# Two residual layers: group normalisation, then 3x3 convolution, on eight images

A Trainium2 kernel in raw Bass, and a series of changes to it. Each change is traced through the code, then its result is given.

The kernel runs eight windows, each one layer on one pair of images, and each window takes 86 units of image rows: 85 full units of twelve rows and one last unit. The scalar engine loads `x_tile` through a ring of four slots and evicts PSUM into `out_tile`, the tensor engine convolves, Pool stores results and fills pad columns and the first halo, and the vector engine gathers statistics and makes the next window's weights. Layer 0 results go to `mid` in DRAM, and layer 1 windows read them back. In layer 1, partitions 0 to 15 of a slot are copied from the slot before it (first halo, every unit but the first) and partitions 96 to 111 from partitions 32 to 47 of the same slot (second halo, every unit but the last). Explicit semaphores with running counts order all of this across engines.

## The inputs

The reference program's inputs, by name, type and shape:

~~~text
x: float32 [8, 8, 1024, 1024]
L0_conv_weight: float32 [8, 8, 3, 3]
L0_conv_bias: float32 [8]
L1_conv_weight: float32 [8, 8, 3, 3]
L1_conv_bias: float32 [8]
~~~

## The kernel

This version passes the check below.

~~~python
from contextlib import ExitStack
import concourse.bass as bass
from concourse import mybir
F32 = mybir.dt.float32
ALU = mybir.AluOpType
ACT = mybir.ActivationFunctionType
AX_X = mybir.AxisListType.X
P = 128
HALF = P // 2
CH = 8
IMAGES = 8
SIDE = 1024
GROUPS = 4
GROUP_CH = CH // GROUPS
GROUP_SIZE = GROUP_CH * SIDE * SIDE
ROWS = P // CH
EPS = 1e-5
BANK = 512
KW = 3
ROWS_IN = 8
ROWS_OUT = 6
BANDS = 2
UNIT_ROWS = BANDS * ROWS_OUT
UNITS = SIDE // UNIT_ROWS
LAST = UNITS
STEPS = UNITS + 1
LAST_ROW = UNITS * UNIT_ROWS
LAST_ROWS = SIDE - LAST_ROW
LAST_MID = LAST_ROWS - 1
LAST_IN = SIDE - ROWS_IN
PAIRS = IMAGES // 2
BOTH = 2 * GROUPS
RING = 4
HEAD = 5
TRIPS = 15
TAIL = HEAD + TRIPS * RING
VALID = 16
OUT_ROWS = BANDS * ROWS_OUT * CH
STAT_ROWS = 256
X_TRIPS = TRIPS + 1
STATS = 2 * CH * SIDE // STAT_ROWS
STAT_SLOTS = 4
STAT_PARTS = STAT_ROWS * SIDE // P // BANK
PER_GROUP = STATS * STAT_PARTS // BOTH
PAIR = 2 * CH
COLS1 = VALID + CH * ROWS_OUT + VALID
INNER, TOP, BOTTOM = range(3)
FIRST, SECOND, LAST_BAND = range(3)
BLOCKS0 = (((8, 0, 1), (16, 1, 2), (32, 5, 2), (48, 3, 2)),
           ((0, 5, 2), (16, 1, 2), (32, 3, 2)),
           ((16, 5, 2), (48, 7, 1)))
PLACES = ((0, 8, 16, 24, 48, 56, 32, 40), (32, 40, 16, 24, 48, 56, 0, 8))
TAKEN_IN = (range(ROWS_IN), range(1, ROWS_IN), range(LAST_ROWS + 1))
MID_PARTS = 80
assert LAST_ROWS == 4 and TAIL <= UNITS - 18
class Window:
    def __init__(self, w, layer, pair, x_pair=None, x_each=0, x_first=0):
        self.w, self.layer, self.pair = w, layer, pair
        self.parity = w % 2
        self.image = 2 * pair
        self.x_pair, self.x_each, self.x_first = x_pair, x_each, x_first
WINDOWS = (Window(0, 0, 0, 1, 4, 0), Window(1, 0, 1, 2, 2, 0), Window(2, 1, 0, 2, 2, STATS // 2),
           Window(3, 0, 2, 3, 2, 0), Window(4, 1, 1, 3, 2, STATS // 2), Window(5, 0, 3),
           Window(6, 1, 2), Window(7, 1, 3))
def same_layer_before(win):
    return sum(v.layer == win.layer for v in WINDOWS[:win.w])
def x_tiles_before(win):
    return STATS + X_TRIPS * sum(v.x_each for v in WINDOWS[:win.w])
def x_uses_before(win, s):
    return STATS // STAT_SLOTS + X_TRIPS * sum(s < v.x_each for v in WINDOWS[:win.w])
def x_slot(win, j):
    if not win.x_each or j % (RING // win.x_each):
        return None
    return j * win.x_each // RING
class Unit:
    def __init__(self, win, b, k=0):
        self.win, self.b, self.k = win, b, k
        self.last = b == LAST
        self.n = k * RING + b
        self.kind = BOTTOM if self.last else TOP if isinstance(self.n, int) and b == 0 else INNER
        self.bank = b % 2
        at = win.w * STEPS + b
        self.slot, self.turn = at % RING, k + at // RING
        self.count = k * RING + at
        self.layer_count = k * RING + (same_layer_before(win) * STEPS + b)
        at = win.w * UNITS + b
        self.out_slot = RING if self.last else at % RING
        self.out_turn = k + at // RING
    def before(self, d):
        at = self.win.w * STEPS + self.b - d
        if at < 0:
            return None
        w, b = divmod(at, STEPS)
        return Unit(WINDOWS[w], b, self.k) if w == self.win.w else Unit(WINDOWS[w], b)
    def after(self, d):
        w, b = divmod(self.win.w * STEPS + self.b + d, STEPS)
        if w == len(WINDOWS):
            return None
        return Unit(WINDOWS[w], b, self.k) if w == self.win.w else Unit(WINDOWS[w], b)
    def out_before(self):
        if self.last:
            return Unit(WINDOWS[self.win.w - 1], LAST) if self.win.w else None
        at = self.win.w * UNITS + self.b - RING
        if at < 0:
            return None
        w, b = divmod(at, UNITS)
        return Unit(WINDOWS[w], b, self.k) if w == self.win.w else Unit(WINDOWS[w], b)
def last_stores(w):
    return sum(2 if v.layer == 0 else LAST_ROWS for v in WINDOWS[:w])
def in_order(engine, win, step):
    for b in range(HEAD):
        step(Unit(win, b), None)
    with engine.Fori(0, TRIPS) as k:
        for j in range(RING):
            step(Unit(win, HEAD + j, k), (j, k))
    for b in range(TAIL, STEPS):
        step(Unit(win, b), None)
def conv_preact_blocks(nc: bass.Bass, x: bass.AP, taps: bass.AP, bias_in: bass.AP,
                       group_sums: bass.AP, out: bass.AP):
    mid = nc.dram_tensor("mid_dram", (IMAGES, SIDE * CH, SIDE), F32).ap()
    x_rows = x.rearrange("n c h w -> (n c h) w")
    with ExitStack() as ctx:
        def sb(name, shape, dt=F32):
            return ctx.enter_context(nc.sbuf_tensor(name, shape, dt))
        def sem(name):
            return ctx.enter_context(nc.semaphore(name))
        x_tile = sb("x_tile", [P, RING, BANDS, SIDE + 2])
        out_tile = sb("out_tile", [P, RING + 1, 2, SIDE])
        stat_tile = sb("stat_tile", [P, STAT_SLOTS, STAT_PARTS * BANK])
        rows0 = sb("rows0", [P, KW + 1, HALF])
        band0 = sb("band0", [P, KW + 1, 3, HALF])
        rows1 = sb("rows1", [P, 3, KW, HALF])
        band1 = sb("band1", [P, 3, KW, COLS1])
        ident1 = sb("ident1", [P, COLS1])
        same_group = sb("same_group", [P, P])
        bias_col = sb("bias_col", [P, 2])
        one = sb("one", [P, HALF])
        own_group = sb("own_group", [P, 2, 2, BOTH])
        mid_group = sb("mid_group", [P, 3, GROUPS])
        average = sb("average", [P, P])
        wts0 = sb("wts0", [P, 2, KW, 3, HALF])
        wts1 = sb("wts1", [P, 2, 2, 3, KW, COLS1])
        bias0 = sb("bias0", [P, 2, 2, 2])
        bias1 = sb("bias1", [P, 2, 3])
        unused = sb("unused", [P, BANK])
        pad = sb("pad", [P, 2, BANDS, 2])
        ones = sb("ones", [P, BANDS, 2])
        bn_x = sb("bn_x", [P, STATS * STAT_PARTS, 6])
        bn_mid = sb("bn_mid", [P, 2, 2, STEPS * 2, 6])
        mv_x = sb("mv_x", [P, BOTH, 2])
        mv_mid = sb("mv_mid", [P, 3, 2, 2])
        share = sb("share", [P, 3, BOTH])
        mean = sb("mean", [P, BOTH])
        shift = sb("shift", [P, 3, BOTH])
        var = sb("var", [P, BOTH])
        root = sb("root", [P, BOTH])
        rstd = sb("rstd", [P, BOTH])
        newton = sb("newton", [P, BOTH])
        picked = sb("picked", [P, 2, 2, BOTH])
        own_mean = sb("own_mean", [P, 2])
        own_rstd = sb("own_rstd", [P, 2])
        taken = sb("taken", [P, 2])
        conv = ctx.enter_context(nc.psum_tensor("conv", [P, 2, 2, SIDE], F32))
        setup_loaded = sem("setup_loaded")
        SETUP = 16 * (3 * ROWS_IN + sum(len(rows) for rows in TAKEN_IN) + 2)
        bands_zeroed = sem("bands_zeroed")
        constants = sem("constants")
        CONSTANTS = 1 + 2 * (1 + ROWS_OUT) + 5 + 4 * 3
        x_loaded = [sem(f"x_loaded{s}") for s in range(RING)]
        stored = [sem(f"stored{s}") for s in range(RING)]
        stored_last = sem("stored_last")
        stat_loaded = [sem(f"stat_loaded{s}") for s in range(STAT_SLOTS)]
        stat_used = sem("stat_used")
        edge_loaded = sem("edge_loaded")
        first_halo, second_halo = sem("first_halo"), sem("second_halo")
        unit_begun, results_seen = sem("unit_begun"), sem("results_seen")
        conv_done = sem("conv_done")
        evicted_a = sem("evicted_a")
        evicted_v = sem("evicted_v")
        mid_taken = sem("mid_taken")
        mean_share, mean_summed, mean_read = sem("mean_share"), sem("mean_summed"), sem("mean_read")
        var_share, var_summed, var_read = sem("var_share"), sem("var_summed"), sem("var_read")
        root_done = sem("root_done")
        pad_known, pads_written = sem("pad_known"), sem("pads_written")
        taken_known, bias_summed = sem("taken_known"), sem("bias_summed")
        wts_ready = sem("wts_ready")
        chain = sem("chain")
        def row_in(unit, band):
            return LAST_IN if unit.last else unit.n * UNIT_ROWS + ROWS_OUT * band
        def halos_through(unit):
            return same_layer_before(unit.win) * UNITS + unit.n
        AGGREGATE, MEAN, VAR, ROOT, WEIGHTS = (TAIL + RING + d for d in (0, 5, 6, 8, 10))
        BIAS = WEIGHTS + 2
        block = ctx.enter_context(nc.Block())
        @block.sync
        def _(sp):
            def load_stat(pair, t, s, used=None):
                if used is not None:
                    sp.wait_ge(stat_used, used)
                sp.dma_start(stat_tile[:, s],
                             x_rows[bass.ds(t * STAT_ROWS + pair * (2 * CH * SIDE), STAT_ROWS), :]
                             .rearrange("(p a) w -> p (a w)", p=P)).then_inc(stat_loaded[s], 16)
            def window(win):
                def step(unit, in_loop):
                    if not in_loop and unit.b == HEAD - 1:
                        for s in range(win.x_each):
                            load_stat(win.x_pair, win.x_first + s, s,
                                      x_tiles_before(win) + s + 1 - win.x_each)
                    if in_loop and x_slot(win, in_loop[0]) is not None:
                        j, k = in_loop
                        s = x_slot(win, j)
                        load_stat(win.x_pair, k * win.x_each + (win.x_first + s + win.x_each), s,
                                  k * win.x_each + (x_tiles_before(win) + s + 1))
                in_order(sp, win, step)
            for s in range(STAT_SLOTS):
                load_stat(0, s, s)
            with sp.Fori(1, STATS // STAT_SLOTS) as k:
                for s in range(STAT_SLOTS):
                    load_stat(0, k * STAT_SLOTS + s, s, k * STAT_SLOTS + (s + 1 - STAT_SLOTS))
            for win in WINDOWS:
                window(win)
            for s in range(RING):
                sp.wait_ge(stored[s], 32 * len(range(s, len(WINDOWS) * UNITS, RING)))
            sp.wait_ge(stored_last, 16 * last_stores(len(WINDOWS)))
        @block.gpsimd
        def _(pool):
            pool.memset(rows0[:, KW, :], 0.0)
            pool.memset(ident1[:, :], 0.0)
            pool.memset(own_group[:, :, :, :], 0.0)
            pool.memset(mid_group[:, :, :], 0.0)
            pool.memset(average[:, :], 1.0 / P)
            pool.memset(one[:, :], 1.0).then_inc(constants, 1)
            made = [1]
            def alone(instruction):
                made[0] += 1
                instruction.then_inc(constants, 1)
                pool.wait_ge(constants, made[0])
            pool.wait_ge(constants, 1)
            for i in range(2):
                half = slice(HALF * i, HALF * (i + 1))
                alone(pool.affine_select(
                    rows0[half, KW].rearrange("p (t c) -> p t c", c=CH),
                    one[half, :].rearrange("p (t c) -> p t c", c=CH),
                    [[-1, ROWS_IN], [-ROWS_IN, CH]], ALU.is_equal, 0.0, 0, 1))
                for row in range(1, ROWS_OUT + 1):
                    alone(pool.affine_select(
                        ident1[half, VALID + row - 1:VALID + CH * ROWS_OUT:ROWS_OUT],
                        one[half, 0:CH], [[-1, CH]], ALU.is_equal, 0.0, -PLACES[i][row], 1))
            alone(pool.affine_select(own_group[:, 0, 0], one[:, 0:BOTH], [[-2 * ROWS_IN, BOTH]],
                                     ALU.is_ge, 0.0, 0, 1))
            alone(pool.affine_select(own_group[:, 0, 0], own_group[:, 0, 0], [[2 * ROWS_IN, BOTH]],
                                     ALU.is_ge, 0.0, 2 * ROWS_IN - 1, -1))
            alone(pool.tensor_copy(own_group[:, 0, 1], own_group[:, 0, 0]))
            pool.wait_ge(setup_loaded, SETUP)
            for i in range(2):
                alone(pool.tensor_scalar(own_group[:, 1, i, GROUPS * i:GROUPS * (i + 1)],
                                         same_group[:, 0:CH:GROUP_CH],
                                         float(ROWS * GROUP_CH), 0.0, ALU.mult, ALU.add))
            for region, steps, start, end, first, below in (
                    (0, UNITS, 0, P, VALID, VALID + OUT_ROWS),
                    (1, 1, 0, HALF // 2, PAIR, 2 * PAIR),
                    (1, 1, HALF // 2, HALF, PAIR, PAIR + CH),
                    (2, 1, 0, HALF // 2, CH, 2 * CH)):
                part = mid_group[start:end, region]
                alone(pool.tensor_scalar(part, same_group[start:end, 0:CH:GROUP_CH],
                                         float(ROWS * GROUP_CH * P * steps * SIDE / GROUP_SIZE),
                                         0.0, ALU.mult, ALU.add))
                alone(pool.affine_select(part, part, [[0, GROUPS]], ALU.is_ge, 0.0, -first, 1))
                alone(pool.affine_select(part, part, [[0, GROUPS]], ALU.is_ge, 0.0, below - 1, -1))
            def wait_for_result(unit):
                pool.wait_ge(evicted_a, unit.count + 1)
                pool.sem_inc(results_seen)
                if unit.win.layer == 1:
                    pool.wait_ge(evicted_v, unit.layer_count + 1)
                    pool.sem_inc(results_seen)
            def store(unit):
                win, slot = unit.win, unit.out_slot
                if unit.last and win.layer == 0:
                    both = mid[win.image:win.image + 2].rearrange("n r w -> r n w")
                    first = CH + UNITS * OUT_ROWS
                    for at, part, rows in ((0, PAIR, PAIR), (PAIR, 3 * PAIR, CH)):
                        pool.dma_start(both[first + at:first + at + rows],
                                       out_tile[part:part + rows, slot, :]).then_inc(stored_last, 16)
                    return
                if win.layer == 0:
                    extra = CH if isinstance(unit.n, int) and unit.n == 0 else 0
                    for i in range(2):
                        pool.dma_start(mid[win.image + i, bass.ds(unit.n * OUT_ROWS + (CH - extra),
                                                                  OUT_ROWS + extra), :],
                                       out_tile[VALID - extra:VALID + OUT_ROWS, slot, i]) \
                            .then_inc(stored[slot], 16)
                    return
                pair = out[win.image:win.image + 2].rearrange("n c r w -> (n c) r w")
                if unit.last:
                    for r in range(LAST_ROWS):
                        pool.dma_start(pair[:, LAST_ROW + r, :],
                                       out_tile[VALID + r:VALID + OUT_ROWS:ROWS_OUT, slot, 0]) \
                          .then_inc(stored_last, 16)
                    return
                for band in range(BANDS):
                    row = unit.n * UNIT_ROWS + band * ROWS_OUT
                    pool.dma_start(pair[:, bass.ds(row, ROWS_OUT), :],
                                   out_tile[VALID:VALID + OUT_ROWS, slot, band]) \
                        .then_inc(stored[slot], 16)
            pads = [0]
            def write_pads(unit):
                pads[0] += 1
                earlier = unit.before(RING)
                if earlier is not None:
                    pool.wait_ge(conv_done, earlier.count + 1)
                pool.tensor_copy(x_tile[:, unit.slot, :, 0:SIDE + 2:SIDE + 1],
                                 pad[:, unit.win.parity]).then_inc(pads_written, 1)
            def copy_first_halo(unit):
                earlier = unit.before(1)
                pool.wait_ge(x_loaded[earlier.slot], (earlier.turn + 1) * 32)
                pool.sem_inc(results_seen)
                pool.wait_ge(pads_written, pads[0])
                pool.tensor_copy(x_tile[0:PAIR, unit.slot, :, 1:SIDE + 1],
                                 x_tile[HALF:HALF + PAIR, earlier.slot, :, 1:SIDE + 1]) \
                    .then_inc(first_halo, 1)
            pool.wait_ge(pad_known, 1)
            for b in range(RING):
                write_pads(Unit(WINDOWS[0], b))
            for win in WINDOWS:
                def step(unit, in_loop):
                    wait_for_result(unit)
                    store(unit)
                    following = unit.after(RING)
                    if following is not None and following.b < RING and not in_loop \
                            and following.win is not win:
                        if following.b == 0:
                            pool.wait_ge(pad_known, following.win.w + 1)
                        if win.layer == 1:
                            halo = unit if unit.last else unit.after(1)
                            pool.wait_ge(first_halo, halos_through(halo))
                        write_pads(following)
                    following = unit.after(2)
                    if following is not None and following.win.layer == 1 and following.b:
                        copy_first_halo(following)
                in_order(pool, win, step)
        @block.scalar
        def _(act):
            act.dma_start(bias_col[:, :], bias_in).then_inc(setup_loaded, 16)
            act.dma_start(same_group[:, :], group_sums[:, 0, :]).then_inc(setup_loaded, 16)
            act.wait_ge(bands_zeroed, 1)
            for r in range(ROWS_IN):
                lo, hi = max(r - 1, 0), min(r + 2, ROWS_IN)
                columns = slice(CH * (lo - r + 1), CH * (hi - r + 1))
                for i in range(2):
                    act.dma_start(rows0[HALF * i + r:HALF * (i + 1):ROWS_IN, 0:KW,
                                        CH * lo:CH * hi],
                                  taps[0, :, :, columns]).then_inc(setup_loaded, 16)
                for i, kind in ((0, INNER), (0, TOP), (0, BOTTOM), (1, INNER)):
                    if r in TAKEN_IN[kind]:
                        place = HALF * i + PLACES[i][r]
                        act.dma_start(rows1[place:place + CH, kind, :, CH * lo:CH * hi],
                                      taps[1, :, :, columns]).then_inc(setup_loaded, 16)
            def evict(unit):
                win, slot, bank = unit.win, unit.out_slot, unit.bank
                act.wait_ge(conv_done, unit.count + 1)
                earlier = unit.out_before()
                if earlier is not None:
                    if unit.last:
                        act.wait_ge(stored_last, 16 * last_stores(win.w))
                    else:
                        act.wait_ge(stored[slot], unit.out_turn * 32)
                    if earlier.win.layer == 0:
                        act.wait_ge(mid_taken, earlier.layer_count + 1)
                if win.layer == 0:
                    parts = HALF if unit.last else P
                    for i in range(2):
                        last = act.activation(out_tile[0:parts, slot, i], conv[0:parts, bank, i],
                                              ACT.Identity,
                                              bias=bias0[0:parts, win.parity, int(unit.last),
                                                         i:i + 1])
                else:
                    last = act.activation(out_tile[:, slot, 0], conv[:, bank, 0], ACT.Identity,
                                          bias=bias1[:, win.parity, unit.kind:unit.kind + 1])
                last.then_inc(evicted_a, 1)
            def load(unit):
                win, slot = unit.win, unit.slot
                if win.layer == 0 and not unit.last:
                    for band in range(BANDS):
                        rows = x[win.image:win.image + 2, :, bass.ds(row_in(unit, band), ROWS_IN), :]
                        act.dma_start(x_tile[:, slot, band, 1:SIDE + 1],
                                      rows.rearrange("n c r w -> (n c) r w")) \
                            .then_inc(x_loaded[slot], 16)
                    return
                if win.layer == 0:
                    for i in range(2):
                        act.dma_start(x_tile[HALF * i:HALF * (i + 1), slot, 0, 1:SIDE + 1],
                                      x[win.image + i, :, LAST_IN:SIDE, :]) \
                            .then_inc(x_loaded[slot], 16)
                    return
                def load_rows(part, first, rows, done):
                    both = mid[win.image:win.image + 2, bass.ds(first, rows), :]
                    act.dma_start(x_tile[part:part + rows, slot, :, 1:SIDE + 1],
                                  both.rearrange("n r w -> r n w")).then_inc(done, 16)
                first = unit.n * OUT_ROWS + CH
                if unit.last:
                    load_rows(PAIR, first, PAIR, x_loaded[slot])
                    load_rows(3 * PAIR, first + PAIR, CH, x_loaded[slot])
                    return
                if unit.kind == TOP:
                    load_rows(CH, 0, CH, edge_loaded)
                load_rows(VALID, first, MID_PARTS, x_loaded[slot])
                load_rows(P - PAIR, first + MID_PARTS, PAIR, x_loaded[slot])
            def copy_second_halo(unit):
                act.wait_ge(x_loaded[unit.slot], (unit.turn + 1) * 32)
                act.activation(x_tile[HALF + HALF // 2:HALF + HALF // 2 + PAIR, unit.slot, :,
                                      1:SIDE + 1],
                               x_tile[HALF // 2:HALF // 2 + PAIR, unit.slot, :, 1:SIDE + 1],
                               ACT.Identity).then_inc(second_halo, 1)
            def wait_for_mid(win):
                done = next(v.w for v in WINDOWS if v.layer == 0 and v.pair == win.pair) + 1
                for s in range(RING):
                    act.wait_ge(stored[s], 32 * len(range(s, done * UNITS, RING)))
                act.wait_ge(stored_last, 16 * last_stores(done))
            def take_root(n):
                act.wait_ge(var_read, n + 1)
                act.activation(root[:, :], var[:, :], ACT.Sqrt).then_inc(root_done, 1)
            for b in range(RING):
                load(Unit(WINDOWS[0], b))
            take_root(0)
            for win in WINDOWS:
                act.wait_ge(wts_ready, win.w + 1)
                def step(unit, in_loop):
                    if not in_loop and unit.b == ROOT and win.w + 1 < len(WINDOWS):
                        take_root(win.w + 1)
                    evict(unit)
                    following = unit.after(RING)
                    if following is not None:
                        if following.b == 0 and following.win.layer == 1:
                            wait_for_mid(following.win)
                        neighbour = unit.after(1)
                        if win.layer == 1 and neighbour is not None and neighbour.win is win:
                            act.wait_ge(first_halo, halos_through(neighbour))
                        load(following)
                    following = unit.after(2)
                    if following is not None and following.win.layer == 1 and not following.last:
                        copy_second_halo(following)
                in_order(act, win, step)
        @block.tensor
        def _(pe):
            def mean_sum(n, bank):
                pe.wait_ge(mean_share, n + 1)
                regions = 1 if WINDOWS[n].layer == 0 else 3
                for region in range(regions):
                    last = nc.tensor.matmul(conv[:, bank, 1, BANK:BANK + BOTH], average[:, :],
                                            share[:, region], start=(region == 0),
                                            stop=(region == regions - 1))
                last.then_inc(mean_summed, 1)
            def var_sum(n, bank):
                pe.wait_ge(var_share, n + 1)
                regions = 1 if WINDOWS[n].layer == 0 else 3
                for region in range(regions):
                    last = nc.tensor.matmul(conv[:, bank, 1, BANK:BANK + BOTH], average[:, :],
                                            share[:, region], start=(region == 0),
                                            stop=(region == regions - 1))
                last.then_inc(var_summed, 1)
            def own(i):
                return slice(VALID * i, VALID * i + HALF)
            def bias_sum(n, bank):
                pe.wait_ge(taken_known, n + 1)
                if WINDOWS[n].layer == 0:
                    for kind, band, layout in ((0, 0, FIRST), (0, 1, SECOND), (1, 0, LAST_BAND)):
                        for i in range(2):
                            half = slice(HALF * i, HALF * (i + 1))
                            to = conv[HALF * band:HALF * (band + 1), bank, i,
                                      BANK + kind:BANK + kind + 1]
                            for kw in range(KW):
                                last = nc.tensor.matmul(to, band0[half, kw, layout],
                                                        taken[half, 0:1], start=(kw == 0),
                                                        stop=(kw == KW - 1))
                else:
                    for kind in range(3):
                        for i in range(2):
                            to = conv[HALF * i:HALF * (i + 1), bank, 0,
                                      BANK + kind:BANK + kind + 1]
                            for kw in range(KW):
                                nc.tensor.matmul(to, band1[0:HALF, kind, kw, own(i)],
                                                 taken[0:HALF, i:i + 1], start=(kw == 0), stop=False)
                            last = nc.tensor.matmul(to, ident1[0:HALF, own(i)],
                                                    bias_col[0:HALF, 1:2], start=False, stop=True)
                last.then_inc(bias_summed, 1)
            def wait_for_bank(earlier):
                pe.wait_ge(evicted_a, earlier.count + 1)
                if earlier.win.layer == 1:
                    pe.wait_ge(evicted_v, earlier.layer_count + 1)
            def convolve(unit, read=None):
                win, slot, bank = unit.win, unit.slot, unit.bank
                pe.wait_ge(x_loaded[slot], (unit.turn + 1) * 32)
                if win.layer == 1:
                    if unit.kind == TOP:
                        pe.wait_ge(edge_loaded, 16 * (same_layer_before(win) + 1))
                    else:
                        pe.wait_ge(first_halo, halos_through(unit))
                    if not unit.last:
                        pe.wait_ge(second_halo, halos_through(unit) + 1)
                if isinstance(unit.n, int) and unit.n < RING:
                    pe.wait_ge(pads_written, win.w * RING + unit.n + 1)
                pe.sem_inc(unit_begun)
                for c in range(0, SIDE, BANK):
                    if c and read is not None:
                        pe.wait_ge(*read)
                    for kw in range(KW):
                        for half in range(1 if unit.last and win.layer else 2):
                            for middle in range(1 if unit.last and not win.layer else 2):
                                if win.layer == 0:
                                    i, band = half, middle
                                    weights = wts0[HALF * i:HALF * (i + 1), win.parity, kw,
                                                   LAST_BAND if unit.last else band]
                                    to = conv[HALF * band:HALF * (band + 1), bank, i, c:c + BANK]
                                else:
                                    band, i = half, middle
                                    weights = wts1[HALF * band:HALF * (band + 1), win.parity, i,
                                                   INNER if band else unit.kind, kw, own(i)]
                                    to = conv[HALF * i:HALF * (i + 1), bank, band, c:c + BANK]
                                last = nc.tensor.matmul(
                                    to, weights,
                                    x_tile[HALF * half:HALF * (half + 1), slot, middle,
                                           c + kw:c + kw + BANK],
                                    start=(kw == 0), stop=(kw == KW - 1))
                last.then_inc(conv_done, 1)
            pe.wait_ge(setup_loaded, SETUP)
            pe.wait_ge(constants, CONSTANTS)
            mean_sum(0, 0)
            var_sum(0, 1)
            bias_sum(0, 0)
            for win in WINDOWS:
                pe.wait_ge(wts_ready, win.w + 1)
                def step(unit, in_loop):
                    earlier = unit.before(2)
                    if earlier is not None:
                        wait_for_bank(earlier)
                    read = None
                    if not in_loop and win.w + 1 < len(WINDOWS):
                        if unit.b == MEAN:
                            mean_sum(win.w + 1, unit.bank)
                            read = mean_read, win.w + 2
                        if unit.b == VAR:
                            var_sum(win.w + 1, unit.bank)
                            read = var_read, win.w + 2
                        if unit.b == BIAS:
                            bias_sum(win.w + 1, unit.bank)
                            read = wts_ready, win.w + 2
                    convolve(unit, read)
                in_order(pe, win, step)
        @block.vector
        def _(dve):
            steps = [0]
            def after_all(instruction):
                steps[0] += 1
                return instruction.then_inc(chain, 1)
            def wait_for_all():
                dve.wait_ge(chain, steps[0])
            def take_x(t, s):
                for q in range(STAT_PARTS):
                    last = dve.bn_stats(
                        bn_x[:, bass.ds(t * STAT_PARTS + q, 1), :].rearrange("p a b -> p (a b)"),
                        stat_tile[:, s, q * BANK:(q + 1) * BANK])
                last.then_inc(stat_used, 1)
            def take_mid(unit):
                parts = HALF if unit.last else P
                dve.wait_ge(evicted_a, unit.count + 1)
                for i in range(2):
                    for h in range(SIDE // BANK):
                        last = dve.bn_stats(
                            bn_mid[0:parts, unit.win.pair % 2, i, bass.ds(unit.n * 2 + h, 1), :]
                            .rearrange("p a b -> p (a b)"),
                            out_tile[0:parts, unit.out_slot, i, h * BANK:(h + 1) * BANK])
                last.then_inc(mid_taken, 1)
            def evict(unit):
                if unit.last:
                    dve.engine_nop().then_inc(evicted_v, 1)
                    return
                win, slot, bank = unit.win, unit.out_slot, unit.bank
                dve.wait_ge(conv_done, unit.count + 1)
                earlier = unit.out_before()
                if earlier is not None:
                    dve.wait_ge(stored[slot], unit.out_turn * 32)
                    if earlier.win.layer == 0:
                        dve.wait_ge(mid_taken, earlier.layer_count + 1)
                dve.tensor_scalar(out_tile[:, slot, 1], conv[:, bank, 1],
                                  bias1[:, win.parity, INNER:INNER + 1], None, ALU.add) \
                    .then_inc(evicted_v, 1)
            def aggregate_x(g):
                return dve.bn_aggr(mv_x[:, g, :],
                                   bn_x[:, g * PER_GROUP:(g + 1) * PER_GROUP, :]
                                   .rearrange("p a b -> p (a b)"))
            def aggregate_mid(of, region, i):
                first, end = ((0, 2 * UNITS), (2 * UNITS, 2 * STEPS), (0, 2))[region]
                return dve.bn_aggr(mv_mid[:, region, i, :],
                                   bn_mid[:, of.pair % 2, i, first:end, :]
                                   .rearrange("p a b -> p (a b)"))
            def mean_shares(n):
                of = WINDOWS[n]
                wait_for_all()
                if of.layer == 0:
                    dve.tensor_copy(share[:, 0], mv_x[:, :, 0]).then_inc(mean_share, 1)
                    return
                for region in range(3):
                    for i in range(2):
                        last = dve.tensor_scalar(share[:, region, i * GROUPS:(i + 1) * GROUPS],
                                                 mid_group[:, region],
                                                 mv_mid[:, region, i, 0:1], None, ALU.mult)
                last.then_inc(mean_share, 1)
            def var_shares(n, bank):
                of = WINDOWS[n]
                dve.wait_ge(mean_summed, n + 1)
                after_all(dve.tensor_copy(mean[:, :], conv[:, bank, 1, BANK:BANK + BOTH]))
                wait_for_all()
                dve.engine_nop().then_inc(mean_read, 1)
                if of.layer == 0:
                    after_all(dve.tensor_tensor(shift[:, 0], mv_x[:, :, 0], mean[:, :],
                                                ALU.subtract))
                    wait_for_all()
                    after_all(dve.tensor_tensor(shift[:, 0], shift[:, 0], shift[:, 0], ALU.mult))
                    wait_for_all()
                    dve.tensor_tensor(share[:, 0], shift[:, 0], mv_x[:, :, 1], ALU.add) \
                       .then_inc(var_share, 1)
                    return
                for region in range(3):
                    for i in range(2):
                        own = slice(i * GROUPS, (i + 1) * GROUPS)
                        last = dve.tensor_scalar(shift[:, region, own], mean[:, own],
                                                 mv_mid[:, region, i, 0:1], None, ALU.subtract)
                after_all(last)
                wait_for_all()
                after_all(dve.tensor_tensor(shift[:, :, :], shift[:, :, :], shift[:, :, :],
                                            ALU.mult))
                wait_for_all()
                for region in range(3):
                    for i in range(2):
                        own = slice(i * GROUPS, (i + 1) * GROUPS)
                        last = dve.scalar_tensor_tensor(share[:, region, own], shift[:, region, own],
                                                        mv_mid[:, region, i, 1:2],
                                                        mid_group[:, region], ALU.add, ALU.mult)
                last.then_inc(var_share, 1)
            def variance(n, bank):
                dve.wait_ge(var_summed, n + 1)
                dve.tensor_scalar(var[:, :], conv[:, bank, 1, BANK:BANK + BOTH], EPS, None,
                                  ALU.add).then_inc(var_read, 1)
            def make_weights(n):
                win = WINDOWS[n]
                layer, parity = win.layer, win.parity
                dve.wait_ge(root_done, n + 1)
                after_all(dve.reciprocal(rstd[:, :], root[:, :]))
                wait_for_all()
                after_all(dve.tensor_tensor(newton[:, :], rstd[:, :], rstd[:, :], ALU.mult))
                wait_for_all()
                after_all(dve.tensor_tensor(newton[:, :], newton[:, :], var[:, :], ALU.mult))
                wait_for_all()
                after_all(dve.tensor_scalar(newton[:, :], newton[:, :], -0.5, 1.5, ALU.mult,
                                            ALU.add))
                wait_for_all()
                after_all(dve.tensor_tensor(rstd[:, :], rstd[:, :], newton[:, :], ALU.mult))
                wait_for_all()
                for i in range(2):
                    dve.tensor_tensor(picked[:, 0, i], own_group[:, layer, i], mean[:, :], ALU.mult)
                    dve.tensor_tensor(picked[:, 1, i], own_group[:, layer, i], rstd[:, :], ALU.mult)
                after_all(dve.engine_nop())
                wait_for_all()
                dve.tensor_reduce(own_mean[:, :], picked[:, 0], AX_X, ALU.add)
                after_all(dve.tensor_reduce(own_rstd[:, :], picked[:, 1], AX_X, ALU.add))
                wait_for_all()
                after_all(dve.tensor_scalar(taken[:, :], own_mean[:, :], -1.0, None, ALU.mult))
                wait_for_all()
                dve.tensor_tensor(taken[:, :], taken[:, :], own_rstd[:, :], ALU.mult) \
                   .then_inc(taken_known, 1)
                for i in range(2):
                    last = dve.tensor_scalar(pad[:, parity, i], ones[:, i], own_mean[:, i:i + 1],
                                             None, ALU.mult)
                last.then_inc(pad_known, 1)
                if layer == 0:
                    after_all(dve.tensor_scalar(wts0[:, parity], band0[:, 0:KW],
                                                own_rstd[:, 0:1], None, ALU.mult))
                    wait_for_all()
                    dve.tensor_tensor(wts0[:, parity, 1], wts0[:, parity, 1], band0[:, KW], ALU.add)
                else:
                    for i in range(2):
                        last = dve.tensor_scalar(wts1[:, parity, i], band1[:, :, :, :],
                                                 own_rstd[:, i:i + 1], None, ALU.mult)
                    after_all(last)
                    wait_for_all()
                    for i in range(2):
                        for kind in range(3):
                            dve.tensor_tensor(wts1[:, parity, i, kind, 1],
                                              wts1[:, parity, i, kind, 1], ident1[:, :], ALU.add)
            def make_bias(n, bank):
                win = WINDOWS[n]
                dve.wait_ge(bias_summed, n + 1)
                if win.layer == 0:
                    for kind, parts in ((0, P), (1, HALF)):
                        for i in range(2):
                            last = dve.tensor_scalar(bias0[0:parts, win.parity, kind, i:i + 1],
                                                     conv[0:parts, bank, i,
                                                          BANK + kind:BANK + kind + 1],
                                                     bias_col[0:parts, 0:1], None, ALU.add)
                else:
                    last = dve.tensor_copy(bias1[:, win.parity], conv[:, bank, 0, BANK:BANK + 3])
                last.then_inc(wts_ready, 1)
            dve.memset(rows0[:, 0:KW, :], 0.0)
            after_all(dve.memset(rows1[:, :, :, :], 0.0))
            wait_for_all()
            dve.engine_nop().then_inc(bands_zeroed, 1)
            dve.memset(band0[:, :, :, :], 0.0)
            dve.memset(band1[:, :, :, :], 0.0)
            dve.memset(ones[:, :, :], 1.0)
            after_all(dve.memset(unused[:, :], 0.0))
            wait_for_all()
            for parity in range(2):
                for i in range(2):
                    for h in range(2):
                        last = dve.bn_stats(bn_mid[HALF:P, parity, i, 2 * LAST + h, :],
                                            unused[HALF:P, :])
            after_all(last)
            with dve.Fori(0, STATS // STAT_SLOTS) as k:
                for s in range(STAT_SLOTS):
                    dve.wait_ge(stat_loaded[s], (k + 1) * 16)
                    take_x(k * STAT_SLOTS + s, s)
            dve.wait_ge(stat_used, STATS)
            for g in range(BOTH):
                last = aggregate_x(g)
            after_all(last)
            wait_for_all()
            dve.wait_ge(setup_loaded, SETUP)
            dve.wait_ge(constants, CONSTANTS)
            for layout in range(3):
                for column, row, rows in BLOCKS0[layout]:
                    dve.tensor_copy(band0[:, :, layout, column:column + CH * rows],
                                    rows0[:, :, CH * row:CH * (row + rows)])
            for kind in range(3):
                last = dve.tensor_copy(
                    band1[:, kind, :, VALID:VALID + CH * ROWS_OUT]
                    .rearrange("p k (c t) -> p k c t", t=ROWS_OUT),
                    rows1[:, kind, :, CH:CH * (ROWS_OUT + 1)].rearrange("p k (t c) -> p k c t", c=CH))
            after_all(last)
            mean_shares(0)
            var_shares(0, 0)
            variance(0, 1)
            make_weights(0)
            make_bias(0, 0)
            for win in WINDOWS:
                n = win.w + 1
                following = WINDOWS[n] if n < len(WINDOWS) else None
                def prepare(b):
                    if following is None:
                        return
                    at = b - AGGREGATE
                    if 0 <= at < 4:
                        if at == 0:
                            if following.layer == 0:
                                dve.wait_ge(stat_used, x_tiles_before(following))
                            else:
                                dve.wait_ge(mid_taken, (following.pair + 1) * STEPS)
                        if following.layer == 0:
                            for g in range(2 * at, 2 * at + 2):
                                last = aggregate_x(g)
                        elif at < 2:
                            last = aggregate_mid(following, 0, at)
                        else:
                            aggregate_mid(following, at - 1, 0)
                            last = aggregate_mid(following, at - 1, 1)
                        after_all(last)
                        if at == 3:
                            mean_shares(n)
                    if b == MEAN:
                        var_shares(n, b % 2)
                    if b == VAR:
                        variance(n, b % 2)
                    if b == WEIGHTS:
                        make_weights(n)
                    if b == BIAS:
                        make_bias(n, b % 2)
                def step(unit, in_loop):
                    if not in_loop:
                        prepare(unit.b)
                    j, k = in_loop or (unit.b - TAIL, TRIPS)
                    if 0 <= j < RING and x_slot(win, j) is not None:
                        s = x_slot(win, j)
                        dve.wait_ge(stat_loaded[s], (k + (x_uses_before(win, s) + 1)) * 16)
                        take_x(k * win.x_each + (win.x_first + s), s)
                    if win.layer:
                        evict(unit)
                    else:
                        take_mid(unit)
                in_order(dve, win, step)
def _taps(weight, np):
    return np.transpose(np.asarray(weight)[:, :, ::-1, :], (1, 3, 2, 0)).reshape(CH, KW, -1)
def _group_sums(np):
    channel, row = np.arange(P) % CH, np.arange(P) // CH
    same = (channel[:, None] // GROUP_CH) == (channel[None, :] // GROUP_CH)
    inner = (row >= 1) & (row <= ROWS - 2)
    parts = (same / (ROWS * GROUP_CH), same * inner[:, None] / GROUP_SIZE,
             same * (row == 0)[:, None] / GROUP_SIZE,
             same * (row == ROWS - 1)[:, None] / GROUP_SIZE)
    return np.ascontiguousarray(np.stack(parts, axis=1), dtype=np.float32)
def kernel(x, L0_conv_weight, L0_conv_bias, L1_conv_weight, L1_conv_bias):
    import numpy as np
    import concourse.bacc as bacc
    from concourse.bass_utils import run_bass_kernel_spmd
    biases = np.stack([np.asarray(L0_conv_bias), np.asarray(L1_conv_bias)], axis=1)
    arrays = {
        "x_dram": np.ascontiguousarray(x),
        "taps_dram": np.ascontiguousarray(np.stack([_taps(L0_conv_weight, np),
                                                    _taps(L1_conv_weight, np)])),
        "bias_dram": np.ascontiguousarray(np.tile(biases, (ROWS, 1))),
        "group_sums_dram": _group_sums(np),
    }
    nc = bacc.Bacc("TRN2", target_bir_lowering=False, num_devices=1)
    args = [nc.dram_tensor(name, a.shape, mybir.dt.from_np(a.dtype), kind="ExternalInput").ap()
            for name, a in arrays.items()]
    out = nc.dram_tensor("out_dram", (IMAGES, CH, SIDE, SIDE), F32, kind="ExternalOutput").ap()
    conv_preact_blocks(nc, *args, out)
    result = run_bass_kernel_spmd(nc, [arrays], core_ids=[0])
    return result.results[0]["out_dram"]
~~~

## The check

Each version is built for the chip and then run in the instruction-level simulator with its race detector on. The run must end, and the outputs must be finite and agree with the reference within bounds. A version can fail by a data race (a PSUM bank conflict among them), a semaphore race, a deadlock, NaN or inf, wrong values, a read of memory that it has not written, or a refusal by the build. The simulator fills memory that was never written with NaN and refuses most reads of bytes that still belong to an earlier tile.

## Change 1, to the kernel above

~~~diff
--- before.py
+++ after.py
@@ -318,6 +318,14 @@
                 pool.tensor_copy(x_tile[0:PAIR, unit.slot, :, 1:SIDE + 1],
                                  x_tile[HALF:HALF + PAIR, earlier.slot, :, 1:SIDE + 1]) \
                     .then_inc(first_halo, 1)
+            def copy_second_halo(unit):
+                pool.wait_ge(x_loaded[unit.slot], (unit.turn + 1) * 32)
+                pool.sem_inc(results_seen)
+                pool.wait_ge(pads_written, pads[0])
+                pool.tensor_copy(x_tile[HALF + HALF // 2:HALF + HALF // 2 + PAIR, unit.slot, :,
+                                        1:SIDE + 1],
+                                 x_tile[HALF // 2:HALF // 2 + PAIR, unit.slot, :, 1:SIDE + 1]) \
+                    .then_inc(second_halo, 1)
             pool.wait_ge(pad_known, 1)
             for b in range(RING):
                 write_pads(Unit(WINDOWS[0], b))
@@ -333,10 +341,16 @@
                         if win.layer == 1:
                             halo = unit if unit.last else unit.after(1)
                             pool.wait_ge(first_halo, halos_through(halo))
+                            pool.wait_ge(second_halo, min(halos_through(halo) + 1,
+                                                          halos_through(halo) - halo.n + UNITS))
+                        elif unit.last and following.win.layer == 1:
+                            pool.wait_ge(second_halo, same_layer_before(following.win) * UNITS + 1)
                         write_pads(following)
                     following = unit.after(2)
                     if following is not None and following.win.layer == 1 and following.b:
                         copy_first_halo(following)
+                    if following is not None and following.win.layer == 1 and not following.last:
+                        copy_second_halo(following)
                 in_order(pool, win, step)
         @block.scalar
         def _(act):
@@ -405,12 +419,6 @@
                     load_rows(CH, 0, CH, edge_loaded)
                 load_rows(VALID, first, MID_PARTS, x_loaded[slot])
                 load_rows(P - PAIR, first + MID_PARTS, PAIR, x_loaded[slot])
-            def copy_second_halo(unit):
-                act.wait_ge(x_loaded[unit.slot], (unit.turn + 1) * 32)
-                act.activation(x_tile[HALF + HALF // 2:HALF + HALF // 2 + PAIR, unit.slot, :,
-                                      1:SIDE + 1],
-                               x_tile[HALF // 2:HALF // 2 + PAIR, unit.slot, :, 1:SIDE + 1],
-                               ACT.Identity).then_inc(second_halo, 1)
             def wait_for_mid(win):
                 done = next(v.w for v in WINDOWS if v.layer == 0 and v.pair == win.pair) + 1
                 for s in range(RING):
@@ -436,9 +444,6 @@
                         if win.layer == 1 and neighbour is not None and neighbour.win is win:
                             act.wait_ge(first_halo, halos_through(neighbour))
                         load(following)
-                    following = unit.after(2)
-                    if following is not None and following.win.layer == 1 and not following.last:
-                        copy_second_halo(following)
                 in_order(act, win, step)
         @block.tensor
         def _(pe):
~~~

The change moves `copy_second_halo` from the scalar engine to Pool and adds `second_halo` waits before `write_pads` at window boundaries. Two things are to be checked: whether each count of `second_halo` awaited there comes from a copy that Pool has already issued, and whether each Pool copy is ordered against the loads, pad writes and matmuls that touch the same `x_tile` slot.

Pool issues the second copy of unit b in step b - 2, for units 0 to 84, so a layer 1 window has 85. With earlier windows' copies as base, the `min` gives base + 84 in step 82 and base + 85 in steps 83 to 85, and the `elif` gives 1, 86 and 171 for a unit 0 copied in step 84. All these counts are issued.

Each copy waits for `x_loaded`, `convolve` waits for `second_halo`, and both `write_pads` and the scalar `load` reuse a slot behind `conv_done`. Within one slot the order holds.

Across slots it breaks where window 6 meets window 7, both layer 1. Step 84 issues the copy for window 7 unit 0, number 256. Step 85 takes the first branch, waits for min(256, 255) = 255, and issues `write_pads`. The copy's sixteen lanes are Q7 core 0's share and read partitions 32 to 47; `write_pads` reads those partitions of `pad` on core 2. The Trainium skill's page "GPSIMD Engine Reference" states that consecutive Pool instructions do not hold cores back, so two cores can read the same partitions at the same time, which the race detector counts as a race.

Verdict: it fails with a data race.

Result: the version failed with a data race.

~~~text
RaceCondition: Serialization hazard (Pool instruction with Q7 core 0 reading SBUF partitions 32-47 then Pool instruction with Q7 core 2 reading SBUF partitions 32-47): the earlier instruction is Pool instruction #1790 and engine Pool is only synchronized with Pool instructions through #1789 when the current instruction issues; two Q7 cores both reading, or both writing, the same 16 SBUF partitions at the same time can corrupt data and hang the Pool engine (seen on trn2 hardware). Make the Pool engine wait for the earlier instruction's completion before it issues the current one.
Earlier instruction:
I-2855 :  PL TensorCopy wait:S[pads_written]>=31 out=[dt.float32@x_tile_set+792073:[[8208, 16], [1026, 2], [1, 1024]]] in=[dt.float32@x_tile_set+266761:[[8208, 16], [1026, 2], [1, 1024]]]  update:S[second_halo]++1
Current instruction:
[cut]
~~~

## Change 2, to the kernel above

~~~diff
--- before.py
+++ after.py
@@ -302,7 +302,7 @@
                     pool.dma_start(pair[:, bass.ds(row, ROWS_OUT), :],
                                    out_tile[VALID:VALID + OUT_ROWS, slot, band]) \
                         .then_inc(stored[slot], 16)
-            pads = [0]
+            pads, copied = [0], [0, 0]
             def write_pads(unit):
                 pads[0] += 1
                 earlier = unit.before(RING)
@@ -318,6 +318,18 @@
                 pool.tensor_copy(x_tile[0:PAIR, unit.slot, :, 1:SIDE + 1],
                                  x_tile[HALF:HALF + PAIR, earlier.slot, :, 1:SIDE + 1]) \
                     .then_inc(first_halo, 1)
+                if isinstance(unit.n, int):
+                    copied[0] = halos_through(unit)
+            def copy_second_halo(unit):
+                pool.wait_ge(x_loaded[unit.slot], (unit.turn + 1) * 32)
+                pool.sem_inc(results_seen)
+                pool.wait_ge(pads_written, pads[0])
+                pool.tensor_copy(x_tile[HALF + HALF // 2:HALF + HALF // 2 + PAIR, unit.slot, :,
+                                        1:SIDE + 1],
+                                 x_tile[HALF // 2:HALF // 2 + PAIR, unit.slot, :, 1:SIDE + 1]) \
+                    .then_inc(second_halo, 1)
+                if isinstance(unit.n, int):
+                    copied[1] = halos_through(unit) + 1
             pool.wait_ge(pad_known, 1)
             for b in range(RING):
                 write_pads(Unit(WINDOWS[0], b))
@@ -337,6 +349,8 @@
                     following = unit.after(2)
                     if following is not None and following.win.layer == 1 and following.b:
                         copy_first_halo(following)
+                    if following is not None and following.win.layer == 1 and not following.last:
+                        copy_second_halo(following)
                 in_order(pool, win, step)
         @block.scalar
         def _(act):
@@ -405,12 +419,6 @@
                     load_rows(CH, 0, CH, edge_loaded)
                 load_rows(VALID, first, MID_PARTS, x_loaded[slot])
                 load_rows(P - PAIR, first + MID_PARTS, PAIR, x_loaded[slot])
-            def copy_second_halo(unit):
-                act.wait_ge(x_loaded[unit.slot], (unit.turn + 1) * 32)
-                act.activation(x_tile[HALF + HALF // 2:HALF + HALF // 2 + PAIR, unit.slot, :,
-                                      1:SIDE + 1],
-                               x_tile[HALF // 2:HALF // 2 + PAIR, unit.slot, :, 1:SIDE + 1],
-                               ACT.Identity).then_inc(second_halo, 1)
             def wait_for_mid(win):
                 done = next(v.w for v in WINDOWS if v.layer == 0 and v.pair == win.pair) + 1
                 for s in range(RING):
@@ -436,9 +444,6 @@
                         if win.layer == 1 and neighbour is not None and neighbour.win is win:
                             act.wait_ge(first_halo, halos_through(neighbour))
                         load(following)
-                    following = unit.after(2)
-                    if following is not None and following.win.layer == 1 and not following.last:
-                        copy_second_halo(following)
                 in_order(act, win, step)
         @block.tensor
         def _(pe):
~~~

The change moves `copy_second_halo` from the scalar engine to Pool and records progress in `copied`, leaving the waits before `write_pads` as they were. Two things are to be checked: whether `write_pads` is ordered after the Pool `copy_second_halo` on the same `x_tile` slot, and whether the scalar engine's `load` into a slot is ordered after the Pool copy that reads it.

`write_pads(unit)` waits for `conv_done` of the unit four earlier, the last user of that slot. If that unit is layer 1 and not its window's last, which has no second copy, its `convolve` waited for `second_halo` at `halos_through(unit) + 1`. So on one slot the pad write follows the copy.

The scalar engine's `load(following)` refills the slot of `unit` after `evict(unit)` has waited for `conv_done`, behind the same `second_halo` wait. That order holds too.

What remains is two Pool instructions on different slots. In step 84 of window 1, `following` is window 2 unit 0, and Pool issues its copy, which reads partitions 32 to 47 of slot 0 in core 0's sixteen lanes. In step 85 `win.layer` is 0, so no halo wait is made, and `write_pads` for window 2 unit 3 waits only for `conv_done` of window 1's last unit. It reads all 128 partitions of `pad`, with 32 to 47 on core 2. The Trainium skill's page "GPSIMD Engine Reference" gives no barrier between cores across consecutive Pool instructions. `copied` is recorded and never awaited, so the two reads are unordered, a data race.

Verdict: it fails with a data race.

Result: the version failed with a data race.

~~~text
RaceCondition: Serialization hazard (Pool instruction with Q7 core 0 reading SBUF partitions 32-47 then Pool instruction with Q7 core 2 reading SBUF partitions 32-47): the earlier instruction is Pool instruction #396 and engine Pool is only synchronized with Pool instructions through #395 when the current instruction issues; two Q7 cores both reading, or both writing, the same 16 SBUF partitions at the same time can corrupt data and hang the Pool engine (seen on trn2 hardware). Make the Pool engine wait for the earlier instruction's completion before it issues the current one.
Earlier instruction:
I-852 :  PL TensorCopy wait:S[pads_written]>=11 out=[dt.float32@x_tile_set+787969:[[8208, 16], [1026, 2], [1, 1024]]] in=[dt.float32@x_tile_set+262657:[[8208, 16], [1026, 2], [1, 1024]]]  update:S[second_halo]++1
Current instruction:
[cut]
~~~

## Change 3, to the kernel above

This one passes the check and is taken as given; a later change starts from it.

~~~diff
--- before.py
+++ after.py
@@ -318,6 +318,14 @@
                 pool.tensor_copy(x_tile[0:PAIR, unit.slot, :, 1:SIDE + 1],
                                  x_tile[HALF:HALF + PAIR, earlier.slot, :, 1:SIDE + 1]) \
                     .then_inc(first_halo, 1)
+            def copy_second_halo(unit):
+                pool.wait_ge(x_loaded[unit.slot], (unit.turn + 1) * 32)
+                pool.sem_inc(results_seen)
+                pool.wait_ge(pads_written, pads[0])
+                pool.tensor_copy(x_tile[HALF + HALF // 2:HALF + HALF // 2 + PAIR, unit.slot, :,
+                                        1:SIDE + 1],
+                                 x_tile[HALF // 2:HALF // 2 + PAIR, unit.slot, :, 1:SIDE + 1]) \
+                    .then_inc(second_halo, 1)
             pool.wait_ge(pad_known, 1)
             for b in range(RING):
                 write_pads(Unit(WINDOWS[0], b))
~~~

## Change 4, on top of change 3

~~~diff
--- before.py
+++ after.py
@@ -302,7 +302,7 @@
                     pool.dma_start(pair[:, bass.ds(row, ROWS_OUT), :],
                                    out_tile[VALID:VALID + OUT_ROWS, slot, band]) \
                         .then_inc(stored[slot], 16)
-            pads = [0]
+            pads, copied = [0], [0, 0]
             def write_pads(unit):
                 pads[0] += 1
                 earlier = unit.before(RING)
@@ -318,6 +318,8 @@
                 pool.tensor_copy(x_tile[0:PAIR, unit.slot, :, 1:SIDE + 1],
                                  x_tile[HALF:HALF + PAIR, earlier.slot, :, 1:SIDE + 1]) \
                     .then_inc(first_halo, 1)
+                if isinstance(unit.n, int):
+                    copied[0] = halos_through(unit)
             def copy_second_halo(unit):
                 pool.wait_ge(x_loaded[unit.slot], (unit.turn + 1) * 32)
                 pool.sem_inc(results_seen)
@@ -326,6 +328,8 @@
                                         1:SIDE + 1],
                                  x_tile[HALF // 2:HALF // 2 + PAIR, unit.slot, :, 1:SIDE + 1]) \
                     .then_inc(second_halo, 1)
+                if isinstance(unit.n, int):
+                    copied[1] = halos_through(unit) + 1
             pool.wait_ge(pad_known, 1)
             for b in range(RING):
                 write_pads(Unit(WINDOWS[0], b))
@@ -338,13 +342,14 @@
                             and following.win is not win:
                         if following.b == 0:
                             pool.wait_ge(pad_known, following.win.w + 1)
-                        if win.layer == 1:
-                            halo = unit if unit.last else unit.after(1)
-                            pool.wait_ge(first_halo, halos_through(halo))
+                        pool.wait_ge(first_halo, copied[0])
+                        pool.wait_ge(second_halo, copied[1])
                         write_pads(following)
                     following = unit.after(2)
                     if following is not None and following.win.layer == 1 and following.b:
                         copy_first_halo(following)
+                    if following is not None and following.win.layer == 1 and not following.last:
+                        copy_second_halo(following)
                 in_order(pool, win, step)
         @block.scalar
         def _(act):
@@ -444,9 +449,6 @@
                         if win.layer == 1 and neighbour is not None and neighbour.win is win:
                             act.wait_ge(first_halo, halos_through(neighbour))
                         load(following)
-                    following = unit.after(2)
-                    if following is not None and following.win.layer == 1 and not following.last:
-                        copy_second_halo(following)
                 in_order(act, win, step)
         @block.tensor
         def _(pe):
~~~

The change moves the `copy_second_halo` calls from the scalar engine to Pool and makes Pool wait, before boundary `write_pads` calls, for halo counts recorded in `copied`. Two things are to be checked: whether `copied` holds reachable counts covering the copies that must precede each such `write_pads`, and whether each Pool copy finishes before `convolve` reads, or `load` overwrites, its `x_tile` slot.

`copied` starts at `[0, 0]`, and Pool's earliest halo copy stands in step 84 of window 1, so earlier waits pass at 0. That copy, for window 2 unit 0, sets `copied[1]` to 1, and step 85 waits for it before `write_pads`. Loop units hold a register in `n` and record nothing, but the unrolled tail records again. At step 82 of window 2 the entries are 83 and 84: first copies of units 1 to 83, second copies of units 0 to 83, exactly the numbers issued. At the `write_pads` call in step 85 of window 6 `copied[1]` is 3 * 85 + 1 = 256, which includes window 7 unit 0. Each counted copy stands earlier on Pool's own queue, so every count is reachable, and `write_pads` never overlaps a copy on another Q7 core.

Each second copy waits for `x_loaded[unit.slot]` at `(unit.turn + 1) * 32`, both loads of the slot that `x_loaded` counts. Pool alone adds to `second_halo`, once per layer 1 unit except the last, so `convolve`'s wait for `halos_through(unit) + 1` includes the unit's own copy. `load(following)` refills the slot after `evict(unit)` has waited for `conv_done`, behind those matmuls.

Verdict: it passes the check.

Result: the version passed the check.

## Change 5, to the kernel above

~~~diff
--- before.py
+++ after.py
@@ -333,6 +333,10 @@
                         if win.layer == 1:
                             halo = unit if unit.last else unit.after(1)
                             pool.wait_ge(first_halo, halos_through(halo))
+                            pool.wait_ge(second_halo, min(halos_through(halo) + 1,
+                                                          halos_through(halo) - halo.n + UNITS))
+                        elif unit.last and following.win.layer == 1:
+                            pool.wait_ge(second_halo, same_layer_before(following.win) * UNITS + 1)
                         write_pads(following)
                     following = unit.after(2)
                     if following is not None and following.win.layer == 1 and following.b:
~~~

The change makes Pool wait on `second_halo` before the `write_pads` calls at boundaries out of or into layer 1 windows, while the scalar engine still issues `copy_second_halo`. Two things are to be checked: whether the scalar engine can reach each awaited count without progress that Pool is holding back, and whether the `min` expression never exceeds the number of copies issued by then.

In each step Pool first runs `wait_for_result(unit)`, which waits for `evicted_a` at `unit.count + 1`. The scalar engine adds that count in `evict(unit)` of its own step b, and its copy for unit b + 1 stood at the end of step b - 1, ahead on the same strict FIFO queue. The `elif` counts, 1, 86 and 171, belong to unit 0 of windows 2, 4 and 6; those copies stand in scalar step 84, and Pool asks in step 85 after seeing that step's eviction. Every awaited copy is therefore already past its own `x_loaded` wait, and nothing that Pool holds back is needed.

A layer 1 window makes 85 second copies, for units 0 to 84. With earlier windows' copies as base, step 82 waits for base + 84, through unit 83, and step 83 for base + 85, through unit 84. In steps 84 and 85 `halo` is the last unit, `halos_through(halo) + 1` is base + 86, and the `min` takes base + 85. For window 6 that is 170 + 85 = 255, all issued. In window 7 `unit.after(RING)` is `None` from step 82 on, so no wait is emitted there.

Verdict: it passes the check.

Result: the version passed the check.
